# A change to a kernel

A Trainium2 kernel in Tile for eight cores. Each change is traced through the code before it is run; then its result is given, and at the end why.

## The inputs

From the reference program:

~~~python
kernel_name = 'mk_perceiver_d1_seqx_r4_5b818a'
~~~

The reference program's inputs, by name, type and shape, before any split over the cores:

~~~text
x: bfloat16 [2, 256, 256]
ctx_1024: bfloat16 [2, 4096, 256]
L0_xattn_w_q: bfloat16 [256, 1024]
L0_xattn_w_k: bfloat16 [256, 1024]
L0_xattn_w_v: bfloat16 [256, 1024]
L0_xattn_w_o: bfloat16 [1024, 256]
L0_attn_wq: bfloat16 [256, 256]
L0_attn_wk: bfloat16 [256, 256]
L0_attn_wv: bfloat16 [256, 256]
L0_attn_wo: bfloat16 [256, 256]
L0_ffn_Wg: bfloat16 [256, 8]
L0_ffn_bg: bfloat16 [8]
L0_ffn_W1: bfloat16 [8, 256, 256]
L0_ffn_b1: bfloat16 [8, 256]
L0_ffn_W2: bfloat16 [8, 256, 256]
L0_ffn_b2: bfloat16 [8, 256]
~~~

## The kernel

This version passes the check below.

~~~python
import numpy as np
import ml_dtypes
import concourse.bass as bass
import concourse.tile as tile
from concourse import mybir
BF = mybir.dt.bfloat16
F32 = mybir.dt.float32
AF = mybir.ActivationFunctionType
ALU = mybir.AluOpType
AX = mybir.AxisListType
ENG = mybir.EngineType
GROUPS = [list(range(8))]
EPS = 1e-5
BIG = 2.0**100
def input_shard_spec():
    return {}
def kernel(tc, ins, outs):
    nc = tc.nc
    x, ctx = ins["x"], ins["ctx_1024"]
    out = outs[0]
    with (
        tc.sbuf_pool(name="const", bufs=1) as cp,
        tc.sbuf_pool(name="big", bufs=1) as bp,
        tc.sbuf_pool(name="work", bufs=2) as wp,
        tc.sbuf_pool(name="probs", bufs=4) as prp,
    ):
        xs = cp.tile([128, 4, 256], BF, name="xs")
        xt = x[:, :, :].rearrange("b (t p) d -> p (b t) d", p=128)
        ctxT = bp.tile([128, 2, 8192], BF, name="ctxT")
        def load_ctx(c):
            nc.sync.dma_start_transpose(
                out=ctxT[:, :, c * 512 : (c + 1) * 512],
                in_=ctx[c // 8, (c % 8) * 512 : (c % 8 + 1) * 512, :],
            )
        pid = nc.scalar.partition_id()
        nc.sync.dma_start(out=xs[:, 0:2, :], in_=xt[:, 0:2, :])
        load_ctx(0)
        nc.sync.dma_start(out=xs[:, 2:4, :], in_=xt[:, 2:4, :])
        for c in range(1, 16):
            load_ctx(c)
        ident_d = nc.inline_tensor(np.eye(128, dtype=ml_dtypes.bfloat16))
        ident = cp.tile([128, 128], BF, name="ident")
        nc.gpsimd.dma_start(out=ident[:], in_=ident_d[:, :])
        wq = cp.tile([128, 2, 128], BF, name="wq")
        wk = cp.tile([128, 2, 128], BF, name="wk")
        wv = cp.tile([128, 2, 128], BF, name="wv")
        for w_t, w_d in ((wk, "L0_xattn_w_k"), (wq, "L0_xattn_w_q"), (wv, "L0_xattn_w_v")):
            nc.scalar.dma_start(
                out=w_t[:],
                in_=ins[w_d][:, bass.ds(pid * 128, 128)].rearrange("(t p) n -> p t n", p=128),
            )
        x_own = cp.tile([128, 256], BF, name="x_own")
        xv = x[:, :, :].rearrange("b (t q) d -> (b t) q d", q=128)
        for h in range(2):
            for s in range(4):
                nc.scalar.dma_start(
                    out=x_own[h * 64 + s * 16 : h * 64 + (s + 1) * 16, :], in_=xv[s, bass.ds(pid * 16, 16), :]
                )
        pw = cp.tile([128, 2], F32, name="pw")
        nc.vector.memset(pw[:], -0.5)
        eps_t = cp.tile([128, 1], F32, name="eps_t")
        nc.vector.memset(eps_t[:], EPS)
        va = bp.tile([128, 64, 2, 65], BF, name="va")
        nc.gpsimd.memset(va[:, :, :, 64:65], 1.0)
        half_np = np.zeros((128, 8), dtype=np.float32)
        half_np[:64, 0:5] = (1.0, 1.0, 0.0, 0.0, 1.0)
        half_np[64:, 0:5] = (-4.0, 4.0, 2.0, 2.0, 0.0)
        half_d = nc.inline_tensor(half_np)
        hc = cp.tile([128, 8], F32, name="hc")
        nc.gpsimd.dma_start(out=hc[:], in_=half_d[:, :])
        ramp_d = nc.inline_tensor(np.tile(np.arange(8, dtype=np.float32), (64, 1)))
        ramp = cp.tile([64, 8], F32, name="ramp")
        nc.gpsimd.dma_start(out=ramp[:], in_=ramp_d[:, :])
        wg = cp.tile([128, 2, 8], BF, name="wg")
        nc.gpsimd.dma_start(out=wg[:], in_=ins["L0_ffn_Wg"][:, :].rearrange("(t p) e -> p t e", p=128))
        bg = cp.tile([1, 8], BF, name="bg")
        nc.gpsimd.dma_start(out=bg[:], in_=ins["L0_ffn_bg"][:].rearrange("(o e) -> o e", o=1))
        ones1 = cp.tile([1, 64], BF, name="ones1")
        nc.gpsimd.memset(ones1[:], 1.0)
        wn = bp.tile([128, 3, 2, 256], BF, name="wn")
        wo1 = bp.tile([128, 8, 256], BF, name="wo1")
        w1 = bp.tile([128, 16, 256], BF, name="w1")
        w2 = bp.tile([128, 16, 256], BF, name="w2")
        maskb = bp.tile([16, 8, 256], BF, name="maskb")
        b2x = bp.tile([16, 256], BF, name="b2x")
        mask_np = np.zeros((16, 8, 256), dtype=ml_dtypes.bfloat16)
        for e in range(8):
            mask_np[e, e, :] = BIG
        mask_d = nc.inline_tensor(mask_np)
        def after(c, dst):
            nc.gpsimd.tensor_copy(dst, ctxT[: dst.shape[0], 0, c * 512 : c * 512 + 1])
        after(5, wn[:, 0, 0, 0:1])
        for i, n in enumerate(("L0_attn_wq", "L0_attn_wk", "L0_attn_wv")):
            nc.gpsimd.dma_start(out=wn[:, i], in_=ins[n][:, :].rearrange("(t p) d -> p t d", p=128))
        after(14, wo1[:, 0, 0:1])
        nc.gpsimd.dma_start(out=wo1[:], in_=ins["L0_xattn_w_o"][:, :].rearrange("(r p) n -> p r n", p=128))
        after(15, w1[:, 0, 0:1])
        nc.gpsimd.dma_start(out=w1[:], in_=ins["L0_ffn_W1"][:, :, :].rearrange("e (t p) i -> p (e t) i", p=128))
        after(15, w2[:, 0, 0:1])
        nc.gpsimd.dma_start(out=w2[:], in_=ins["L0_ffn_W2"][:, :, :].rearrange("e (t p) i -> p (e t) i", p=128))
        after(15, maskb[:, 0, 0:1])
        nc.gpsimd.dma_start(out=maskb[0:8], in_=mask_d[0:8])
        for e in range(8):
            nc.gpsimd.dma_start(out=maskb[8:16, e, :], in_=ins["L0_ffn_b1"][:, :])
        nc.gpsimd.dma_start(out=b2x[0:8], in_=mask_d[8:16, 0, :])
        nc.gpsimd.dma_start(out=b2x[8:16], in_=ins["L0_ffn_b2"][:, :])
        oT = cp.tile([128, 8, 4, 16], BF, name="oT")
        wqkvT = bp.tile([128, 2, 768], BF, name="wqkvT")
        woT = bp.tile([128, 2, 256], BF, name="woT")
        xc = cp.tile([64, 256], F32, name="xc")
        with tc.psum_pool(name="acc", bufs=1) as accp, tc.psum_pool(name="ps", bufs=3) as pp:
            qT = cp.tile([128, 512], BF, name="qT")
            kT = bp.tile([128, 8192], BF, name="kT")
            xnT = cp.tile([128, 4, 2, 128], BF, name="xnT")
            def queries(b):
                st = wp.tile([128, 2, 6], F32, name="st")
                mv = wp.tile([128, 2, 2], F32, name="mv")
                rs = wp.tile([128, 2], F32, name="rs")
                xn = wp.tile([128, 2, 256], BF, name="xn")
                for t in range(2):
                    nc.vector.bn_stats(st[:, t, :], xs[:, 2 * b + t, :])
                for t in range(2):
                    nc.vector.bn_aggr(mv[:, t, :], st[:, t, :])
                nc.gpsimd.tensor_scalar(rs[:].rearrange("p (t o) -> p t o", o=1), mv[:, :, 1:2], EPS, None, ALU.add)
                nc.gpsimd.tensor_tensor(rs[:], rs[:], pw[:], ALU.pow)
                tp = pp.tile([128, 4, 128], BF, name="tp", tag="sc")
                for t in range(2):
                    nc.vector.tensor_scalar(
                        xn[:, t, :], xs[:, 2 * b + t, :], mv[:, t, 0:1], rs[:, t : t + 1], ALU.subtract, ALU.mult
                    )
                    for d in range(2):
                        nc.tensor.transpose(tp[:, 2 * t + d, :], xn[:, t, d * 128 : (d + 1) * 128], ident[:])
                nc.vector.tensor_copy(xnT[:, 2 * b : 2 * b + 2, :, :], tp[:].rearrange("p (t d) n -> p t d n", t=2))
                qp = pp.tile([128, 256], F32, name="qp", tag="sc")
                for d in range(2):
                    nc.tensor.matmul(qp[:], wq[:, d, :], xnT[:, 2 * b : 2 * b + 2, d, :], start=d == 0, stop=d == 1)
                nc.vector.tensor_copy(qT[:, b * 256 : (b + 1) * 256], qp[:])
            def proj(c):
                kv = pp.tile([128, 2, 512], F32, name="kv", tag="sc")
                sl = slice(c * 512, (c + 1) * 512)
                for d in range(2):
                    nc.tensor.matmul(kv[:, 0, :], wk[:, d, :], ctxT[:, d, sl], start=d == 0, stop=d == 1)
                for t in range(4):
                    for d in range(2):
                        nc.tensor.matmul(
                            kv[:, 1, t * 128 : (t + 1) * 128],
                            ctxT[:, d, c * 512 + t * 128 : c * 512 + (t + 1) * 128],
                            wv[:, d, :],
                            start=d == 0,
                            stop=d == 1,
                        )
                nc.vector.tensor_copy(kT[:, sl], kv[:, 0, :])
                nc.vector.tensor_copy(
                    va[:, c * 4 : (c + 1) * 4, :, 0:64],
                    kv[:, 1, :].rearrange("p (t h e) -> p t h e", t=4, h=2),
                )
            def scores(i):
                b = i // 16
                sc = pp.tile([128, 2, 2, 256], F32, name="sc", tag="sc")
                for t in range(2):
                    k0 = (2 * i + t) * 128
                    for h in range(2):
                        nc.tensor.matmul(
                            sc[:, h, t, :],
                            kT[64 * h : 64 * h + 64, k0 : k0 + 128],
                            qT[64 * h : 64 * h + 64, b * 256 : (b + 1) * 256],
                            start=True,
                            stop=True,
                        )
                pr = prp.tile([128, 2, 2, 256], BF, name="pr")
                nc.scalar.activation(pr[:], sc[:], AF.Exp, scale=0.125)
                return pr
            o_ps = [accp.tile([128, 2, 2, 65], F32, name=f"o_ps{b}") for b in range(2)]
            def attend(i, pr):
                b = i // 16
                for t in range(2):
                    kt = 2 * i + t
                    for qt in range(2):
                        for h in range(2):
                            nc.tensor.matmul(
                                o_ps[b][:, qt, h, :],
                                pr[:, h, t, qt * 128 : (qt + 1) * 128],
                                va[:, kt, h, :],
                                start=(kt % 32 == 0 and qt == 0 and h == 0),
                                stop=kt % 32 == 31,
                                skip_group_check=True,
                            )
            def finish(b):
                rl = wp.tile([128, 2, 2, 1], F32, name="rl")
                on = wp.tile([128, 2, 2, 64], BF, name="on")
                nc.vector.reciprocal(rl[:], o_ps[b][:, :, :, 64:65])
                nc.vector.tensor_tensor(on[:], o_ps[b][:, :, :, 0:64], rl[:].to_broadcast([128, 2, 2, 64]), ALU.mult)
                ot = pp.tile([128, 2, 128], BF, name="ot", tag="sc")
                for t in range(2):
                    nc.tensor.transpose(ot[:, t, :], on[:, t, :, :], ident[:])
                nc.vector.tensor_copy(
                    oT[:, :, 2 * b : 2 * b + 2, :].rearrange("p s t q -> p t s q"),
                    ot[:].rearrange("p t (s q) -> p t s q", s=8),
                )
            wc = bp.tile([128, 3, 2, 256], BF, name="wc")
            scratch = nc.dram_tensor("wc_rows", [768, 256], BF)
            def centre(i):
                for t in range(2):
                    st = wp.tile([128, 6], F32, name="wst")
                    mv = wp.tile([128, 2], F32, name="wmv")
                    nc.vector.bn_stats(st[:], wn[:, i, t, :])
                    nc.vector.bn_aggr(mv[:], st[:])
                    nc.vector.tensor_scalar(wc[:, i, t, :], wn[:, i, t, :], mv[:, 0:1], None, ALU.subtract)
                nc.sync.dma_start(
                    out=scratch[i * 256 : (i + 1) * 256, :].rearrange("(t p) d -> p t d", p=128), in_=wc[:, i]
                )
                nc.sync.dma_start_transpose(
                    out=wqkvT[:, :, i * 256 : (i + 1) * 256], in_=scratch[i * 256 : (i + 1) * 256, :]
                )
            with tc.manual_schedule(engines={ENG.PE, ENG.Activation, ENG.DVE}):
                proj(0)
                queries(0)
                prev = []
                for c in range(16):
                    if c + 1 < 16:
                        proj(c + 1)
                    cur = [(2 * c, scores(2 * c)), (2 * c + 1, scores(2 * c + 1))]
                    for i, pr in prev:
                        attend(i, pr)
                    if c == 2:
                        queries(1)
                    if c in (5, 6, 7):
                        centre(c - 5)
                    if c == 10:
                        st = wp.tile([64, 6], F32, name="xst")
                        mv = wp.tile([64, 2], F32, name="xmv")
                        nc.vector.bn_stats(st[:], x_own[0:64, :])
                        nc.vector.bn_aggr(mv[:], st[:])
                        nc.vector.tensor_scalar(xc[:], x_own[0:64, :], mv[:, 0:1], None, ALU.subtract)
                    if c == 9:
                        finish(0)
                    prev = cur
                for i, pr in prev:
                    attend(i, pr)
                finish(1)
            nc.sync.dma_start_transpose(out=woT[:], in_=ins["L0_attn_wo"][:, :])
        g1 = cp.tile([128, 8, 64], BF, name="g1")
        with tc.collective(replica_groups=GROUPS, shared_outs=[g1[:]], sems=1) as cc:
            inc = cc.remote_dma_broadcast_einops(
                g1[:], oT[:].rearrange("p s t q -> p s (t q)"), remote_sem=cc.sems[0], rearrange="R p S f -> S p R f"
            )
            cc.wait_inc(cc.sems[0], inc, acquire=[g1[:]])
        with tc.psum_pool(name="unit", bufs=3) as up, tc.psum_pool(name="misc", bufs=2) as mp:
            def transpose_64(src, name, copy):
                ps = mp.tile([128, 2, 64], BF, name=name + "_ps", tag="m")
                for d in range(2):
                    nc.tensor.transpose(ps[:, d, :], src[:, d * 128 : (d + 1) * 128], ident[0:64, 0:64])
                t = wp.tile([128, 2, 64], BF, name=name)
                copy(t[:], ps[:])
                return t
            x1p = mp.tile([128, 256], F32, name="x1p", tag="m")
            for r in range(8):
                for h in range(2):
                    nc.tensor.matmul(
                        x1p[64 * h : 64 * h + 64, :], g1[:, r, :], wo1[:, r, :], start=r == 0, stop=r == 7, skip_group_check=True
                    )
            x1c = cp.tile([64, 256], BF, name="x1c")
            nc.vector.tensor_tensor(x1c[:], x1p[0:64, :], xc[:], ALU.add)
            x1 = cp.tile([128, 256], F32, name="x1")
            nc.vector.tensor_tensor(x1[:], x1p[:], x_own[:], ALU.add)
            x1T = transpose_64(x1c, "x1T", nc.scalar.copy)
            st1 = wp.tile([128, 6], F32, name="st1")
            mv1 = wp.tile([128, 2], F32, name="mv1")
            rstd = wp.tile([128, 1], F32, name="rstd")
            nc.vector.bn_stats(st1[:], x1[:])
            nc.vector.bn_aggr(mv1[:], st1[:])
            nc.scalar.activation(rstd[:], mv1[:, 1:2], AF.Sqrt, bias=eps_t[:])
            nc.vector.reciprocal(rstd[:], rstd[:])
            rs0 = wp.tile([128, 1], F32, name="rs0")
            nc.vector.tensor_tensor(rs0[:], rstd[:], hc[:, 0:1], ALU.mult)
            qk = mp.tile([128, 256], F32, name="qk", tag="m")
            for d in range(2):
                for h in range(2):
                    nc.tensor.matmul(
                        qk[64 * h : 64 * h + 64, :],
                        x1T[:, d, :],
                        wqkvT[:, d, h * 256 : (h + 1) * 256],
                        start=d == 0,
                        stop=d == 1,
                        skip_group_check=True,
                    )
            vp = mp.tile([64, 256], F32, name="vp", tag="m")
            for d in range(2):
                nc.tensor.matmul(vp[:], x1T[:, d, :], wqkvT[:, d, 512:768], start=d == 0, stop=d == 1)
            sq = wp.tile([128, 256], F32, name="sq")
            nc.scalar.activation(sq[:], qk[:], AF.Square, scale=rstd[:])
            vn = cp.tile([64, 8, 2, 17], BF, name="vn")
            nc.gpsimd.memset(vn[:, :, :, 16:17], 1.0)
            nc.scalar.mul(vn[:, :, :, 0:16], vp[:].rearrange("p (s j e) -> p s j e", s=8, j=2), rstd[0:64, :])
            nrm = wp.tile([128, 16], F32, name="nrm")
            nc.vector.tensor_reduce(nrm[:], sq[:].rearrange("p (h e) -> p h e", e=16), AX.X, ALU.add)
            beta = wp.tile([128, 16], F32, name="beta")
            coef = wp.tile([128, 16], F32, name="coef")
            nc.vector.tensor_scalar(beta[:], nrm[:], -1.0, None, ALU.add)
            nc.vector.reciprocal(beta[:], beta[:])
            nc.vector.tensor_scalar(coef[:], beta[:], rs0[:], None, ALU.mult)
            aug = cp.tile([128, 4, 8, 16], BF, name="aug")
            nc.gpsimd.memset(aug[:], 0.0)
            bview = beta[:].rearrange("p (s j o) -> p j s o", j=2, o=1)
            for j in range(2):
                nc.vector.tensor_tensor(
                    aug[:, 2 * j, :, :],
                    qk[:].rearrange("p (s j e) -> p j s e", s=8, j=2)[:, j],
                    coef[:].rearrange("p (s j o) -> p j s o", j=2, o=1)[:, j].to_broadcast([128, 8, 16]),
                    ALU.mult,
                )
            nc.gpsimd.tensor_scalar(aug[:, 1::2, :, 0:1], bview, hc[:, 1:2], hc[:, 2:3], ALU.mult, ALU.add)
            nc.gpsimd.tensor_scalar(aug[:, 1::2, :, 1:2], bview, hc[:, 3:4], hc[:, 4:5], ALU.mult, ALU.add)
            at = mp.tile([128, 4, 128], BF, name="at", tag="m")
            for g in range(4):
                nc.tensor.transpose(at[:, g, :], aug[:, g, :, :], ident[:])
            augT = cp.tile([128, 4, 128], BF, name="augT")
            nc.vector.tensor_copy(augT[:], at[:])
            d2 = cp.tile([64, 8, 128], BF, name="d2")
            v2 = cp.tile([128, 4, 34], BF, name="v2")
            with tc.collective(replica_groups=GROUPS, shared_outs=[d2[:], v2[:]], sems=2) as cc:
                inc0 = cc.remote_dma_broadcast_einops(
                    v2[:],
                    vn[:].rearrange("p s j e -> p s (j e)"),
                    remote_sem=cc.sems[0],
                    rearrange="R (s p) S e -> S (R p) s e",
                    sizes={"p": 16},
                )
                inc1 = cc.remote_dma_broadcast_einops(
                    d2[:], augT[:], remote_sem=cc.sems[1], rearrange="R (S p) g e -> S (g p) R e", sizes={"p": 16}
                )
                cc.wait_inc(cc.sems[0], inc0, acquire=[v2[:]])
                cc.wait_inc(cc.sems[1], inc1, acquire=[d2[:]])
            d2v = d2[:].rearrange("p r (c b t q) -> p c b t r q", c=2, b=2, t=2)
            k2 = cp.tile([64, 2, 2, 8, 16], BF, name="k2")
            for b in range(2):
                nc.vector.tensor_copy(k2[:, b], d2v[:, 1, b])
            o2 = mp.tile([128, 4, 2, 17], F32, name="o2", tag="m")
            wgt = {}
            for b in range(2):
                for j in range(2):
                    u = up.tile([128, 2, 256], F32, name="u", tag="u")
                    for t in range(2):
                        nc.tensor.matmul(
                            u[:, t, :],
                            k2[32 * j : 32 * j + 32, b, t, :, :],
                            d2v[32 * j : 32 * j + 32, 0, b],
                            start=True,
                            stop=True,
                        )
                    uf = u[:].rearrange("p t q -> p (t q)")
                    r = bp.tile([128, 512], F32, name=f"r{b}{j}")
                    ss = bp.tile([128, 512], F32, name=f"ss{b}{j}")
                    w = bp.tile([128, 2, 2, 128], BF, name=f"w{b}{j}")
                    if 2 * b + j < 3:
                        nc.scalar.activation(r[:], uf, AF.Relu)
                    else:
                        nc.vector.tensor_scalar(r[:], uf, 0.0, None, ALU.max)
                    nc.vector.scalar_tensor_tensor(ss[:], r[:], 2.0, r[:], ALU.add, ALU.mult)
                    nc.scalar.activation(ss[:], ss[:], AF.Sqrt)
                    nc.vector.scalar_tensor_tensor(
                        w[:].rearrange("p t a q -> p (t a q)"), r[:], 1.0, ss[:], ALU.add, ALU.subtract
                    )
                    wgt[b, j] = w
            for b in range(2):
                for j in range(2):
                    for tq in range(2):
                        for tk in range(2):
                            nc.tensor.matmul(
                                o2[:, 2 * b + tq, j, :],
                                wgt[b, j][:, tk, tq, :],
                                v2[:, 2 * b + tk, j * 17 : (j + 1) * 17],
                                start=tk == 0,
                                stop=tk == 1,
                            )
            r2 = wp.tile([128, 4, 2, 1], F32, name="r2")
            on2 = cp.tile([128, 4, 32], BF, name="on2")
            nc.vector.reciprocal(r2[:], o2[:, :, :, 16:17])
            nc.vector.tensor_tensor(
                on2[:].rearrange("p s (j e) -> p s j e", j=2),
                o2[:, :, :, 0:16],
                r2[:].to_broadcast([128, 4, 2, 16]),
                ALU.mult,
            )
            d3 = cp.tile([64, 8, 32], BF, name="d3")
            with tc.collective(replica_groups=GROUPS, shared_outs=[d3[:]], sems=1) as cc:
                inc = cc.remote_dma_broadcast_einops(
                    d3[:], on2[:], remote_sem=cc.sems[0], rearrange="R (S p) s e -> S (s p) R e", sizes={"p": 16}
                )
                cc.wait_inc(cc.sems[0], inc, acquire=[d3[:]])
            d3T = transpose_64(d3[:].rearrange("p r e -> p (r e)"), "d3T", nc.vector.tensor_copy)
            x2p = mp.tile([128, 256], F32, name="x2p", tag="m")
            for d in range(2):
                for h in range(2):
                    nc.tensor.matmul(
                        x2p[64 * h : 64 * h + 64, :], d3T[:, d, :], woT[:, d, :], start=d == 0, stop=d == 1, skip_group_check=True
                    )
            x2 = cp.tile([128, 256], F32, name="x2")
            nc.vector.tensor_tensor(x2[:], x2p[:], x1[:], ALU.add)
            st2 = wp.tile([64, 6], F32, name="st2")
            mv2 = wp.tile([64, 2], F32, name="mv2")
            sd2 = wp.tile([64, 1], F32, name="sd2")
            xn2 = wp.tile([64, 256], BF, name="xn2")
            nc.vector.bn_stats(st2[:], x2[0:64, :])
            nc.vector.bn_aggr(mv2[:], st2[:])
            nc.scalar.activation(sd2[:], mv2[:, 1:2], AF.Sqrt, bias=eps_t[0:64, :])
            nc.vector.reciprocal(sd2[:], sd2[:])
            nc.vector.tensor_scalar(xn2[:], x2[0:64, :], mv2[:, 0:1], sd2[:], ALU.subtract, ALU.mult)
            xn2T = transpose_64(xn2, "xn2T", nc.vector.tensor_copy)
            with tc.manual_schedule(engines={ENG.PE}):
                lg = mp.tile([64, 8], F32, name="lg", tag="m")
                for d in range(2):
                    nc.tensor.matmul(lg[:], xn2T[:, d, :], wg[:, d, :], start=d == 0, stop=False)
                nc.tensor.matmul(lg[:], ones1[:], bg[:], start=False, stop=True)
                lgs = wp.tile([64, 8], F32, name="lgs")
                nc.vector.tensor_copy(lgs[:], lg[:])
                m8 = wp.tile([64, 8], F32, name="m8")
                i8 = wp.tile([64, 8], mybir.dt.uint32, name="i8")
                nc.vector.max(m8[:], lgs[:])
                nc.vector.max_index(i8[:], m8[:], lgs[:])
                idx = wp.tile([64, 1], F32, name="idx")
                nc.vector.tensor_copy(idx[:], i8[:, 0:1])
                oh = wp.tile([64, 2, 8], BF, name="oh")
                nc.vector.tensor_scalar(oh[:, 1, :], ramp[:], idx[:], None, ALU.is_equal)
                nc.vector.tensor_scalar(oh[:, 0, :], ramp[:], idx[:], -1.0, ALU.not_equal, ALU.mult)
                hps = [up.tile([128, 8, 64], F32, name=f"hp{q}", tag="u") for q in range(2)]
                for e in range(8):
                    for it in range(2):
                        k = 2 * e + it
                        for d in range(2):
                            nc.tensor.matmul(
                                hps[k // 8][:, k % 8, :],
                                w1[:, 2 * e + d, it * 128 : (it + 1) * 128],
                                xn2T[:, d, :],
                                start=k % 8 == 0 and d == 0,
                                stop=False,
                                skip_group_check=True,
                            )
                ohp = mp.tile([16, 64], BF, name="ohp", tag="m")
                nc.tensor.transpose(ohp[:], oh[:].rearrange("p a e -> p (a e)"), ident[0:64, 0:64])
                ohT = wp.tile([16, 64], BF, name="ohT")
                nc.vector.tensor_copy(ohT[:], ohp[:])
                hT = [cp.tile([128, 8, 64], BF, name=f"hT{q}") for q in range(2)]
                for k in range(16):
                    nc.tensor.matmul(
                        hps[k // 8][:, k % 8, :],
                        maskb[:, k // 2, (k % 2) * 128 : (k % 2 + 1) * 128],
                        ohT[:],
                        start=False,
                        stop=True,
                        skip_group_check=True,
                    )
                    if k % 8 == 7:
                        nc.scalar.activation(hT[k // 8][:], hps[k // 8][:], AF.Gelu)
                x2h = cp.tile([128, 128], F32, name="x2h")
                nc.gpsimd.tensor_copy(x2h[0:64, :], x2[0:64, 0:128])
                nc.gpsimd.tensor_copy(x2h[64:128, :], x2[64:128, 128:256])
                y = mp.tile([128, 128], F32, name="y", tag="m")
                for h in range(2):
                    nc.tensor.matmul(
                        y[64 * h : 64 * h + 64, :], ohT[:], b2x[:, h * 128 : (h + 1) * 128], start=True, stop=False, skip_group_check=True
                    )
                for k in range(16):
                    for h in range(2):
                        nc.tensor.matmul(
                            y[64 * h : 64 * h + 64, :],
                            hT[k // 8][:, k % 8, :],
                            w2[:, k, h * 128 : (h + 1) * 128],
                            start=False,
                            stop=k == 15,
                            skip_group_check=True,
                        )
            yo = cp.tile([128, 128], BF, name="yo")
            nc.vector.tensor_tensor(yo[:], y[:], x2h[:], ALU.add)
            fin = cp.tile([128, 8, 128], BF, name="fin")
            with tc.collective(replica_groups=GROUPS, shared_outs=[fin[:]], sems=1) as cc:
                inc = cc.remote_dma_broadcast_einops(
                    fin[:], yo[:], remote_sem=cc.sems[0], repeat="R (t p) f -> S (R p) t f", sizes={"p": 16}
                )
                cc.wait_inc(cc.sems[0], inc, acquire=[fin[:]])
            for h in range(2):
                (nc.sync, nc.scalar)[h].dma_start(
                    out=out[:, :, h * 128 : (h + 1) * 128].rearrange("b (t p) d -> p (b t) d", p=128),
                    in_=fin[:, 4 * h : 4 * h + 4, :],
                )
~~~

## The check

Each version is built for the chip and then run in the instruction-level simulator with its race detector on. The run must end, and the outputs must be finite and agree with the reference within bounds. A version can fail by a data race, a semaphore race, a deadlock, NaN or inf, wrong values, a read of memory that it has not written, or a refusal by the build. The simulator fills memory that was never written with NaN and refuses most reads of bytes that still belong to an earlier tile. Tile gives a tile its slot at its first write; tiles of one tag take their slots in the order in which the code first writes them, while other ready work may be reordered; a deadlock over slots is found when the kernel is built.

## Change 1, to the kernel above

~~~diff
--- before.py
+++ after.py
@@ -56,27 +56,12 @@
                 nc.scalar.dma_start(
                     out=x_own[h * 64 + s * 16 : h * 64 + (s + 1) * 16, :], in_=xv[s, bass.ds(pid * 16, 16), :]
                 )
-        pw = cp.tile([128, 2], F32, name="pw")
+        pw = cp.tile([128, 4], F32, name="pw")
         nc.vector.memset(pw[:], -0.5)
         eps_t = cp.tile([128, 1], F32, name="eps_t")
         nc.vector.memset(eps_t[:], EPS)
         va = bp.tile([128, 64, 2, 65], BF, name="va")
         nc.gpsimd.memset(va[:, :, :, 64:65], 1.0)
-        half_np = np.zeros((128, 8), dtype=np.float32)
-        half_np[:64, 0:5] = (1.0, 1.0, 0.0, 0.0, 1.0)
-        half_np[64:, 0:5] = (-4.0, 4.0, 2.0, 2.0, 0.0)
-        half_d = nc.inline_tensor(half_np)
-        hc = cp.tile([128, 8], F32, name="hc")
-        nc.gpsimd.dma_start(out=hc[:], in_=half_d[:, :])
-        ramp_d = nc.inline_tensor(np.tile(np.arange(8, dtype=np.float32), (64, 1)))
-        ramp = cp.tile([64, 8], F32, name="ramp")
-        nc.gpsimd.dma_start(out=ramp[:], in_=ramp_d[:, :])
-        wg = cp.tile([128, 2, 8], BF, name="wg")
-        nc.gpsimd.dma_start(out=wg[:], in_=ins["L0_ffn_Wg"][:, :].rearrange("(t p) e -> p t e", p=128))
-        bg = cp.tile([1, 8], BF, name="bg")
-        nc.gpsimd.dma_start(out=bg[:], in_=ins["L0_ffn_bg"][:].rearrange("(o e) -> o e", o=1))
-        ones1 = cp.tile([1, 64], BF, name="ones1")
-        nc.gpsimd.memset(ones1[:], 1.0)
         wn = bp.tile([128, 3, 2, 256], BF, name="wn")
         wo1 = bp.tile([128, 8, 256], BF, name="wo1")
         w1 = bp.tile([128, 16, 256], BF, name="w1")
@@ -89,70 +74,61 @@
         mask_d = nc.inline_tensor(mask_np)
         def after(c, dst):
             nc.gpsimd.tensor_copy(dst, ctxT[: dst.shape[0], 0, c * 512 : c * 512 + 1])
-        after(5, wn[:, 0, 0, 0:1])
-        for i, n in enumerate(("L0_attn_wq", "L0_attn_wk", "L0_attn_wv")):
-            nc.gpsimd.dma_start(out=wn[:, i], in_=ins[n][:, :].rearrange("(t p) d -> p t d", p=128))
-        after(14, wo1[:, 0, 0:1])
-        nc.gpsimd.dma_start(out=wo1[:], in_=ins["L0_xattn_w_o"][:, :].rearrange("(r p) n -> p r n", p=128))
-        after(15, w1[:, 0, 0:1])
-        nc.gpsimd.dma_start(out=w1[:], in_=ins["L0_ffn_W1"][:, :, :].rearrange("e (t p) i -> p (e t) i", p=128))
-        after(15, w2[:, 0, 0:1])
-        nc.gpsimd.dma_start(out=w2[:], in_=ins["L0_ffn_W2"][:, :, :].rearrange("e (t p) i -> p (e t) i", p=128))
-        after(15, maskb[:, 0, 0:1])
-        nc.gpsimd.dma_start(out=maskb[0:8], in_=mask_d[0:8])
-        for e in range(8):
-            nc.gpsimd.dma_start(out=maskb[8:16, e, :], in_=ins["L0_ffn_b1"][:, :])
-        nc.gpsimd.dma_start(out=b2x[0:8], in_=mask_d[8:16, 0, :])
-        nc.gpsimd.dma_start(out=b2x[8:16], in_=ins["L0_ffn_b2"][:, :])
         oT = cp.tile([128, 8, 4, 16], BF, name="oT")
         wqkvT = bp.tile([128, 2, 768], BF, name="wqkvT")
         woT = bp.tile([128, 2, 256], BF, name="woT")
         xc = cp.tile([64, 256], F32, name="xc")
-        with tc.psum_pool(name="acc", bufs=1) as accp, tc.psum_pool(name="ps", bufs=3) as pp:
+        with (
+            tc.psum_pool(name="acc", bufs=1) as accp,
+            tc.psum_pool(name="ps", bufs=2) as pp,
+        ):
             qT = cp.tile([128, 512], BF, name="qT")
             kT = bp.tile([128, 8192], BF, name="kT")
             xnT = cp.tile([128, 4, 2, 128], BF, name="xnT")
-            def queries(b):
+            xn = cp.tile([128, 4, 256], BF, name="xn")
+            def normalise(b):
                 st = wp.tile([128, 2, 6], F32, name="st")
                 mv = wp.tile([128, 2, 2], F32, name="mv")
                 rs = wp.tile([128, 2], F32, name="rs")
-                xn = wp.tile([128, 2, 256], BF, name="xn")
                 for t in range(2):
                     nc.vector.bn_stats(st[:, t, :], xs[:, 2 * b + t, :])
                 for t in range(2):
                     nc.vector.bn_aggr(mv[:, t, :], st[:, t, :])
                 nc.gpsimd.tensor_scalar(rs[:].rearrange("p (t o) -> p t o", o=1), mv[:, :, 1:2], EPS, None, ALU.add)
-                nc.gpsimd.tensor_tensor(rs[:], rs[:], pw[:], ALU.pow)
-                tp = pp.tile([128, 4, 128], BF, name="tp", tag="sc")
+                nc.gpsimd.tensor_tensor(rs[:], rs[:], pw[:, 0:2], ALU.pow)
                 for t in range(2):
                     nc.vector.tensor_scalar(
-                        xn[:, t, :], xs[:, 2 * b + t, :], mv[:, t, 0:1], rs[:, t : t + 1], ALU.subtract, ALU.mult
-                    )
+                        xn[:, 2 * b + t, :], xs[:, 2 * b + t, :], mv[:, t, 0:1], rs[:, t : t + 1], ALU.subtract, ALU.mult
+                    )
+            def queries(b):
+                tp = accp.tile([128, 4, 128], BF, name="tp", tag="misc")
+                for t in range(2):
                     for d in range(2):
-                        nc.tensor.transpose(tp[:, 2 * t + d, :], xn[:, t, d * 128 : (d + 1) * 128], ident[:])
+                        nc.tensor.transpose(tp[:, 2 * t + d, :], xn[:, 2 * b + t, d * 128 : (d + 1) * 128], ident[:])
                 nc.vector.tensor_copy(xnT[:, 2 * b : 2 * b + 2, :, :], tp[:].rearrange("p (t d) n -> p t d n", t=2))
-                qp = pp.tile([128, 256], F32, name="qp", tag="sc")
+                qp = accp.tile([128, 256], F32, name="qp", tag="misc")
                 for d in range(2):
                     nc.tensor.matmul(qp[:], wq[:, d, :], xnT[:, 2 * b : 2 * b + 2, d, :], start=d == 0, stop=d == 1)
                 nc.vector.tensor_copy(qT[:, b * 256 : (b + 1) * 256], qp[:])
-            def proj(c):
-                kv = pp.tile([128, 2, 512], F32, name="kv", tag="sc")
+            def proj_k(c, copy):
+                kp = accp.tile([128, 512], F32, name="kp", tag="kp")
                 sl = slice(c * 512, (c + 1) * 512)
                 for d in range(2):
-                    nc.tensor.matmul(kv[:, 0, :], wk[:, d, :], ctxT[:, d, sl], start=d == 0, stop=d == 1)
+                    nc.tensor.matmul(kp[:], wk[:, d, :], ctxT[:, d, sl], start=d == 0, stop=d == 1)
+                copy(kT[:, sl], kp[:])
+            def proj_v(c):
+                vp = accp.tile([128, 4, 128], F32, name="vp", tag="vp")
                 for t in range(4):
                     for d in range(2):
                         nc.tensor.matmul(
-                            kv[:, 1, t * 128 : (t + 1) * 128],
+                            vp[:, t, :],
                             ctxT[:, d, c * 512 + t * 128 : c * 512 + (t + 1) * 128],
                             wv[:, d, :],
                             start=d == 0,
                             stop=d == 1,
                         )
-                nc.vector.tensor_copy(kT[:, sl], kv[:, 0, :])
                 nc.vector.tensor_copy(
-                    va[:, c * 4 : (c + 1) * 4, :, 0:64],
-                    kv[:, 1, :].rearrange("p (t h e) -> p t h e", t=4, h=2),
+                    va[:, c * 4 : (c + 1) * 4, :, 0:64], vp[:].rearrange("p t (h e) -> p t h e", h=2)
                 )
             def scores(i):
                 b = i // 16
@@ -170,29 +146,32 @@
                 pr = prp.tile([128, 2, 2, 256], BF, name="pr")
                 nc.scalar.activation(pr[:], sc[:], AF.Exp, scale=0.125)
                 return pr
-            o_ps = [accp.tile([128, 2, 2, 65], F32, name=f"o_ps{b}") for b in range(2)]
+            acc = {}
             def attend(i, pr):
                 b = i // 16
+                if i % 16 == 0:
+                    acc[b] = accp.tile([128, 2, 2, 65], F32, name="o_ps", tag="acc")
                 for t in range(2):
                     kt = 2 * i + t
                     for qt in range(2):
                         for h in range(2):
                             nc.tensor.matmul(
-                                o_ps[b][:, qt, h, :],
+                                acc[b][:, qt, h, :],
                                 pr[:, h, t, qt * 128 : (qt + 1) * 128],
                                 va[:, kt, h, :],
                                 start=(kt % 32 == 0 and qt == 0 and h == 0),
                                 stop=kt % 32 == 31,
                                 skip_group_check=True,
                             )
-            def finish(b):
+            on = [cp.tile([128, 2, 2, 64], BF, name=f"on{b}") for b in range(2)]
+            def divide(b):
                 rl = wp.tile([128, 2, 2, 1], F32, name="rl")
-                on = wp.tile([128, 2, 2, 64], BF, name="on")
-                nc.vector.reciprocal(rl[:], o_ps[b][:, :, :, 64:65])
-                nc.vector.tensor_tensor(on[:], o_ps[b][:, :, :, 0:64], rl[:].to_broadcast([128, 2, 2, 64]), ALU.mult)
-                ot = pp.tile([128, 2, 128], BF, name="ot", tag="sc")
-                for t in range(2):
-                    nc.tensor.transpose(ot[:, t, :], on[:, t, :, :], ident[:])
+                nc.vector.reciprocal(rl[:], acc[b][:, :, :, 64:65])
+                nc.vector.tensor_tensor(on[b][:], acc[b][:, :, :, 0:64], rl[:].to_broadcast([128, 2, 2, 64]), ALU.mult)
+            def turn(b):
+                ot = accp.tile([128, 2, 128], BF, name="ot", tag="misc")
+                for t in range(2):
+                    nc.tensor.transpose(ot[:, t, :], on[b][:, t, :, :], ident[:])
                 nc.vector.tensor_copy(
                     oT[:, :, 2 * b : 2 * b + 2, :].rearrange("p s t q -> p t s q"),
                     ot[:].rearrange("p t (s q) -> p t s q", s=8),
@@ -212,32 +191,72 @@
                 nc.sync.dma_start_transpose(
                     out=wqkvT[:, :, i * 256 : (i + 1) * 256], in_=scratch[i * 256 : (i + 1) * 256, :]
                 )
-            with tc.manual_schedule(engines={ENG.PE, ENG.Activation, ENG.DVE}):
-                proj(0)
+            with tc.manual_schedule(engines={ENG.PE, ENG.Activation, ENG.DVE, ENG.Pool}):
+                tiny = cp.tile([128, 1], F32, name="tiny")
+                nc.scalar.activation(tiny[:], eps_t[:], AF.Exp)
+                normalise(0)
+                proj_k(0, nc.scalar.copy)
                 queries(0)
+                proj_v(0)
+                normalise(1)
+                half_np = np.zeros((128, 8), dtype=np.float32)
+                half_np[:64, 0:5] = (1.0, 1.0, 0.0, 0.0, 1.0)
+                half_np[64:, 0:5] = (-4.0, 4.0, 2.0, 2.0, 0.0)
+                half_d = nc.inline_tensor(half_np)
+                hc = cp.tile([128, 8], F32, name="hc")
+                nc.gpsimd.dma_start(out=hc[:], in_=half_d[:, :])
+                ramp_d = nc.inline_tensor(np.tile(np.arange(8, dtype=np.float32), (64, 1)))
+                ramp = cp.tile([64, 8], F32, name="ramp")
+                nc.gpsimd.dma_start(out=ramp[:], in_=ramp_d[:, :])
+                wg = cp.tile([128, 2, 8], BF, name="wg")
+                nc.gpsimd.dma_start(out=wg[:], in_=ins["L0_ffn_Wg"][:, :].rearrange("(t p) e -> p t e", p=128))
+                bg = cp.tile([1, 8], BF, name="bg")
+                nc.gpsimd.dma_start(out=bg[:], in_=ins["L0_ffn_bg"][:].rearrange("(o e) -> o e", o=1))
+                ones1 = cp.tile([1, 64], BF, name="ones1")
+                nc.gpsimd.memset(ones1[:], 1.0)
+                after(5, wn[:, 0, 0, 0:1])
+                for i, n in enumerate(("L0_attn_wq", "L0_attn_wk", "L0_attn_wv")):
+                    nc.gpsimd.dma_start(out=wn[:, i], in_=ins[n][:, :].rearrange("(t p) d -> p t d", p=128))
+                after(14, wo1[:, 0, 0:1])
+                nc.gpsimd.dma_start(out=wo1[:], in_=ins["L0_xattn_w_o"][:, :].rearrange("(r p) n -> p r n", p=128))
+                after(15, w1[:, 0, 0:1])
+                nc.gpsimd.dma_start(out=w1[:], in_=ins["L0_ffn_W1"][:, :, :].rearrange("e (t p) i -> p (e t) i", p=128))
+                after(15, w2[:, 0, 0:1])
+                nc.gpsimd.dma_start(out=w2[:], in_=ins["L0_ffn_W2"][:, :, :].rearrange("e (t p) i -> p (e t) i", p=128))
+                after(15, maskb[:, 0, 0:1])
+                nc.gpsimd.dma_start(out=maskb[0:8], in_=mask_d[0:8])
+                for e in range(8):
+                    nc.gpsimd.dma_start(out=maskb[8:16, e, :], in_=ins["L0_ffn_b1"][:, :])
+                nc.gpsimd.dma_start(out=b2x[0:8], in_=mask_d[8:16, 0, :])
+                nc.gpsimd.dma_start(out=b2x[8:16], in_=ins["L0_ffn_b2"][:, :])
                 prev = []
                 for c in range(16):
                     if c + 1 < 16:
-                        proj(c + 1)
+                        proj_k(c + 1, nc.scalar.copy if c == 0 else nc.vector.tensor_copy)
+                        proj_v(c + 1)
                     cur = [(2 * c, scores(2 * c)), (2 * c + 1, scores(2 * c + 1))]
                     for i, pr in prev:
                         attend(i, pr)
                     if c == 2:
                         queries(1)
-                    if c in (5, 6, 7):
-                        centre(c - 5)
-                    if c == 10:
+                    if c in (10, 11, 12):
+                        centre(c - 10)
+                    if c == 13:
                         st = wp.tile([64, 6], F32, name="xst")
                         mv = wp.tile([64, 2], F32, name="xmv")
                         nc.vector.bn_stats(st[:], x_own[0:64, :])
                         nc.vector.bn_aggr(mv[:], st[:])
                         nc.vector.tensor_scalar(xc[:], x_own[0:64, :], mv[:, 0:1], None, ALU.subtract)
+                    if c == 8:
+                        divide(0)
                     if c == 9:
-                        finish(0)
+                        turn(0)
                     prev = cur
+                nc.scalar.activation(tiny[:], eps_t[:], AF.Sqrt)
                 for i, pr in prev:
                     attend(i, pr)
-                finish(1)
+                divide(1)
+                turn(1)
             nc.sync.dma_start_transpose(out=woT[:], in_=ins["L0_attn_wo"][:, :])
         g1 = cp.tile([128, 8, 64], BF, name="g1")
         with tc.collective(replica_groups=GROUPS, shared_outs=[g1[:]], sems=1) as cc:
@@ -245,7 +264,7 @@
                 g1[:], oT[:].rearrange("p s t q -> p s (t q)"), remote_sem=cc.sems[0], rearrange="R p S f -> S p R f"
             )
             cc.wait_inc(cc.sems[0], inc, acquire=[g1[:]])
-        with tc.psum_pool(name="unit", bufs=3) as up, tc.psum_pool(name="misc", bufs=2) as mp:
+        with tc.psum_pool(name="unit", bufs=4) as up, tc.psum_pool(name="misc", bufs=4) as mp:
             def transpose_64(src, name, copy):
                 ps = mp.tile([128, 2, 64], BF, name=name + "_ps", tag="m")
                 for d in range(2):
@@ -332,43 +351,52 @@
                 cc.wait_inc(cc.sems[0], inc0, acquire=[v2[:]])
                 cc.wait_inc(cc.sems[1], inc1, acquire=[d2[:]])
             d2v = d2[:].rearrange("p r (c b t q) -> p c b t r q", c=2, b=2, t=2)
-            k2 = cp.tile([64, 2, 2, 8, 16], BF, name="k2")
-            for b in range(2):
-                nc.vector.tensor_copy(k2[:, b], d2v[:, 1, b])
+            k2 = [cp.tile([64, 2, 8, 16], BF, name=f"k2_{b}") for b in range(2)]
+            nc.vector.tensor_copy(k2[0][:], d2v[:, 1, 0])
+            nc.gpsimd.tensor_copy(k2[1][:], d2v[:, 1, 1])
             o2 = mp.tile([128, 4, 2, 17], F32, name="o2", tag="m")
-            wgt = {}
-            for b in range(2):
-                for j in range(2):
-                    u = up.tile([128, 2, 256], F32, name="u", tag="u")
-                    for t in range(2):
-                        nc.tensor.matmul(
-                            u[:, t, :],
-                            k2[32 * j : 32 * j + 32, b, t, :, :],
-                            d2v[32 * j : 32 * j + 32, 0, b],
-                            start=True,
-                            stop=True,
-                        )
-                    uf = u[:].rearrange("p t q -> p (t q)")
-                    r = bp.tile([128, 512], F32, name=f"r{b}{j}")
-                    ss = bp.tile([128, 512], F32, name=f"ss{b}{j}")
-                    w = bp.tile([128, 2, 2, 128], BF, name=f"w{b}{j}")
-                    if 2 * b + j < 3:
-                        nc.scalar.activation(r[:], uf, AF.Relu)
-                    else:
-                        nc.vector.tensor_scalar(r[:], uf, 0.0, None, ALU.max)
-                    nc.vector.scalar_tensor_tensor(ss[:], r[:], 2.0, r[:], ALU.add, ALU.mult)
-                    nc.scalar.activation(ss[:], ss[:], AF.Sqrt)
-                    nc.vector.scalar_tensor_tensor(
-                        w[:].rearrange("p t a q -> p (t a q)"), r[:], 1.0, ss[:], ALU.add, ALU.subtract
-                    )
-                    wgt[b, j] = w
+            us, rr, ss, wgt = [], [], [], []
+            for n in range(4):
+                b, j = n // 2, n % 2
+                u = up.tile([128, 2, 256], F32, name="u", tag="u")
+                for t in range(2):
+                    nc.tensor.matmul(
+                        u[:, t, :],
+                        k2[b][32 * j : 32 * j + 32, t, :, :],
+                        d2v[32 * j : 32 * j + 32, 0, b],
+                        start=True,
+                        stop=True,
+                    )
+                us.append(u[:].rearrange("p t q -> p (t q)"))
+                rr.append(bp.tile([128, 512], F32, name=f"cm{n}"))
+                ss.append(bp.tile([128, 512], F32, name=f"rt{n}"))
+                wgt.append(bp.tile([128, 2, 2, 128], BF, name=f"wgt{n}"))
+            def clamp_a(n):
+                nc.scalar.activation(rr[n][:], us[n], AF.Relu)
+            def clamp_v(n):
+                nc.vector.tensor_scalar(rr[n][:], us[n], 0.0, None, ALU.max)
+            def square(n):
+                nc.vector.scalar_tensor_tensor(ss[n][:], rr[n][:], 2.0, rr[n][:], ALU.add, ALU.mult)
+            def root(n):
+                nc.scalar.activation(ss[n][:], ss[n][:], AF.Sqrt)
+            def weight(n):
+                nc.vector.scalar_tensor_tensor(
+                    wgt[n][:].rearrange("p t a q -> p (t a q)"), rr[n][:], 1.0, ss[n][:], ALU.add, ALU.subtract
+                )
+            with tc.manual_schedule(engines={ENG.Activation, ENG.DVE}):
+                for f, n in (
+                    (clamp_v, 0), (clamp_a, 1), (clamp_a, 2), (square, 0), (clamp_a, 3), (square, 1), (root, 0),
+                    (square, 2), (root, 1), (square, 3), (root, 2), (root, 3),
+                    (weight, 0), (weight, 1), (weight, 2), (weight, 3),
+                ):
+                    f(n)
             for b in range(2):
                 for j in range(2):
                     for tq in range(2):
                         for tk in range(2):
                             nc.tensor.matmul(
                                 o2[:, 2 * b + tq, j, :],
-                                wgt[b, j][:, tk, tq, :],
+                                wgt[2 * b + j][:, tk, tq, :],
                                 v2[:, 2 * b + tk, j * 17 : (j + 1) * 17],
                                 start=tk == 0,
                                 stop=tk == 1,
@@ -412,12 +440,10 @@
                 for d in range(2):
                     nc.tensor.matmul(lg[:], xn2T[:, d, :], wg[:, d, :], start=d == 0, stop=False)
                 nc.tensor.matmul(lg[:], ones1[:], bg[:], start=False, stop=True)
-                lgs = wp.tile([64, 8], F32, name="lgs")
-                nc.vector.tensor_copy(lgs[:], lg[:])
                 m8 = wp.tile([64, 8], F32, name="m8")
                 i8 = wp.tile([64, 8], mybir.dt.uint32, name="i8")
-                nc.vector.max(m8[:], lgs[:])
-                nc.vector.max_index(i8[:], m8[:], lgs[:])
+                nc.vector.max(m8[:], lg[:])
+                nc.vector.max_index(i8[:], m8[:], lg[:])
                 idx = wp.tile([64, 1], F32, name="idx")
                 nc.vector.tensor_copy(idx[:], i8[:, 0:1])
                 oh = wp.tile([64, 2, 8], BF, name="oh")
@@ -427,6 +453,11 @@
                 for e in range(8):
                     for it in range(2):
                         k = 2 * e + it
+                        if k == 12:
+                            ohp = mp.tile([16, 64], BF, name="ohp", tag="m")
+                            nc.tensor.transpose(ohp[:], oh[:].rearrange("p a e -> p (a e)"), ident[0:64, 0:64])
+                            ohT = wp.tile([16, 64], BF, name="ohT")
+                            nc.vector.tensor_copy(ohT[:], ohp[:])
                         for d in range(2):
                             nc.tensor.matmul(
                                 hps[k // 8][:, k % 8, :],
@@ -436,10 +467,6 @@
                                 stop=False,
                                 skip_group_check=True,
                             )
-                ohp = mp.tile([16, 64], BF, name="ohp", tag="m")
-                nc.tensor.transpose(ohp[:], oh[:].rearrange("p a e -> p (a e)"), ident[0:64, 0:64])
-                ohT = wp.tile([16, 64], BF, name="ohT")
-                nc.vector.tensor_copy(ohT[:], ohp[:])
                 hT = [cp.tile([128, 8, 64], BF, name=f"hT{q}") for q in range(2)]
                 for k in range(16):
                     nc.tensor.matmul(
@@ -472,14 +499,16 @@
                         )
             yo = cp.tile([128, 128], BF, name="yo")
             nc.vector.tensor_tensor(yo[:], y[:], x2h[:], ALU.add)
-            fin = cp.tile([128, 8, 128], BF, name="fin")
+            fin = cp.tile([128, 4, 256], BF, name="fin")
             with tc.collective(replica_groups=GROUPS, shared_outs=[fin[:]], sems=1) as cc:
-                inc = cc.remote_dma_broadcast_einops(
-                    fin[:], yo[:], remote_sem=cc.sems[0], repeat="R (t p) f -> S (R p) t f", sizes={"p": 16}
-                )
+                inc = 0
+                for h in range(2):
+                    inc += cc.remote_dma_broadcast_einops(
+                        fin[:, :, h * 128 : (h + 1) * 128],
+                        yo[64 * h : 64 * h + 64, :],
+                        remote_sem=cc.sems[0],
+                        repeat="R (s p) f -> S (R p) s f",
+                        sizes={"p": 16},
+                    )
                 cc.wait_inc(cc.sems[0], inc, acquire=[fin[:]])
-            for h in range(2):
-                (nc.sync, nc.scalar)[h].dma_start(
-                    out=out[:, :, h * 128 : (h + 1) * 128].rearrange("b (t p) d -> p (b t) d", p=128),
-                    in_=fin[:, 4 * h : 4 * h + 4, :],
-                )
+            nc.sync.dma_start(out=out[:, :, :].rearrange("b (t p) d -> p (b t) d", p=128), in_=fin[:])
~~~

### Trace

1. The hunks in order, without judgement.
 - `pw` grows to [128, 4]; the `hc`, `ramp`, `wg`, `bg`, `ones1` block and the `after`/weight loads move down into the first `tc.manual_schedule`.
 - PSUM: `ps` falls from 3 to 2 bufs; `acc` (bufs=1) gains tags `misc`, `kp`, `vp`, `acc`.
 - `queries` splits into `normalise`/`queries`; `xn` becomes one `cp` tile [128, 4, 256].
 - `proj` splits into `proj_k`/`proj_v`; `o_ps` becomes tag `acc`, one slot for both batches; `finish` splits into `divide`/`turn` with `on0`, `on1`.
 - The schedule also pins `ENG.Pool`; `tiny` gets an Exp and later a Sqrt; `centre` moves to c=10..12 and `xc` to c=13.
 - `unit` and `misc` pools get 4 bufs each; `k2` becomes two tiles, one copied by GpSimd; the clamp/square/root/weight chain is reordered under a manual schedule.
 - `lgs` is removed; the `ohp` transpose moves to k==12; `fin` becomes [128, 4, 256], filled by two broadcasts on one semaphore; one output DMA remains.

2. PSUM space, first phase. `sc` is [128,2,2,256] F32 = 4096 bytes, two banks, times 2 bufs = 4 banks. `kp` 512×4 = 2048, one bank; `vp` 4×128×4 = 2048, one; `acc` 260×4 = 1040, one; `misc` holds `tp` 1024, `qp` 1024, `ot` 512, one. The total is 8 of the 8 banks that the Trainium skill's PSUM page gives. In the second phase `u` and `hp` are 2048 bytes, 4 slots; the widest `m` tile is 1024 bytes, 4 slots. That is again 8. Both fit exactly.

3. Does the single `acc` slot deadlock? At trip c the attends are for 2(c-1) and 2(c-1)+1. At c=1, `attend(0)` makes `acc[0]`. At c=8, `attend(14)` and `attend(15)` finish batch 0, then `if c == 8: divide(0)` reads it on DVE. At c=9, `attend(16)` makes `acc[1]`, whose first write waits for `divide(0)`. DVE has only the kT/va copies of earlier trips in front of that divide, and their matmuls precede c=9 on PE. At the end `attend(30)`, `attend(31)`, then `divide(1)`. No cycle. The start flag falls on kt=32, qt=0, h=0, so the bank's bits are cleared again; the other three slices then overwrite.

4. The `misc` slot: first writes go tp0, qp0, tp1, qp1, ot0, ot1. PE issues tp0's transposes, then `qp[:]`, which waits for DVE's `xnT` copy of tp0; DVE reaches that copy after `normalise(0)` only. `queries(1)` at c=2 waits on the `qT` copy, long past. `turn(0)` at c=9 needs `on[0]`, from c=8. No tile waits on work behind it.

5. `kp` and `vp`, one slot each. Before the loop: `proj_k(0, nc.scalar.copy)`, `queries(0)`, `proj_v(0)`. At c=0, `proj_k(1)` waits for ACT's copy of kp0; ACT has only the `tiny` Exp in front. `proj_v(1)` waits for DVE's copy of vp0. DVE then runs `normalise(1)`, which waits on Pool's add and pow; Pool has nothing of the loop in front of those. Middle trip c=7: `proj_k(8)` waits for the copy of kp7, issued at c=6. Last, c=15: no projection. The order closes. In `vp` the four t groups run one after another, each complete before the next start clears bits, so data already summed survives.

6. `sc` with 2 slots: `scores(2c)` waits for the Exp of `scores(2c-2)`. That Exp needs a `pr` slot; with four slots it reuses that of tile 2c-6, attended at trip c-2, already ahead on PE. `scores(2c)`'s own Exp reuses 2c-4, attended at trip c-1. No cycle.

7. Does pinning Pool block anything? Pool order is `normalise(0)`'s two ops, `normalise(1)`'s two, the small DMAs, `after(5, ...)`, the wn DMAs, `after(14, ...)`, `after(15, ...)` and the rest. The copies wait for ctx loads on the SP queue, which wait for no Pool work. `centre(0)` at c=10 needs wn, issued ahead of `after(14)`. If Pool sits on chunk 15, nothing in the loop needs later Pool work. `ident`, wanted by `queries(0)`, is a DMA outside the block with no dependency. The early copy into `wn[:, 0, 0, 0:1]` and the DMA over it are both traced, so Tile orders them.

8. Names and first writers. `hc`, `ramp`, `wg`, `bg`, `ones1` are plain function locals, written in the block and read in the second phase. `xn[:, 2 * b + t, :]` is written by `normalise(b)`, both called before trip 0, and read by `queries(b)`. `acc[b]` is filled in `attend`. `pw[:, 0:2]` matches `rs`. `tiny` reads `eps_t`, memset earlier; Exp and Sqrt of 1e-5 are finite and nobody reads the result.

9. Operands of the copies: `vp[:].rearrange("p t (h e) -> p t h e", h=2)` is [128,4,2,64], equal to the `va` slice. `nc.scalar.copy` from PSUM F32 into SBUF BF is legal; the skill lets ScalarE read PSUM. Column 64 of `va` still comes from the memset.

10. The unit phase. `d2v[:, 1, 1]` is [64,2,8,16] like `k2[1]`; GpSimd touches only SBUF there. The matmul uses `k2[b][32 * j : 32 * j + 32, t, :, :]`, 128 columns, against 256 moving columns. Row tiles j=0 and j=1 write different `u` tiles. The skill warns of different row tiles in one bank; four slots give four banks, so that does not arise.

11. The manual chain: DVE clamp0, sq0, sq1, sq2, sq3, weights; ACT clamp1, clamp2, clamp3, root0..root3. sq1 needs clamp1, ahead on ACT; root0 needs sq0; sq3 needs clamp3, which precedes every root; weights need all roots. Acyclic, and each `us[n]` keeps its own slot. `wgt[2 * b + j]` matches n = 2b+j. The arithmetic is the old one.

12. Gate: `nc.vector.max(m8[:], lg[:])` and `max_index` have `lg` as the PSUM tensor; `m8` is in SBUF. The skill allows one PSUM input and exempts that find-index pair besides. At k=12 the transpose of `oh` sits between hp1 matmuls; `ohp` is in an `m` bank, so the bits it clears are not hp1's. `oh` depends only on `lg`, issued earlier. `ohT` exists before the mask matmuls.

13. Final exchange. `yo[64h + 16s + p]` goes to `fin[16R + p, s, 128h + f]`; the shape is 128×4×128 per half. `x_own` was loaded as `h * 64 + s * 16` from `xv[s, pid*16...]`, so s is the (b t) block and 16R+p the row in it. The single output DMA uses `"b (t p) d -> p (b t) d"`, the same indices, all 256 columns written.

14. Can the one semaphore be met too early? `inc +=` adds both expected counts and the single `wait_inc` asks for the sum. The skill warns about an intermediate count met by a later DMA's increments; here no intermediate value is awaited, and the sum needs every increment. That `inc` adds as a number is not shown by a printed line; it is the one builder point left open.

15. SBUF growth: `xn` and `on` move from two `wp` slots to equal bytes in `cp`, `lgs` goes, `tiny` is small. No sum is needed.

16. Weighing: no fault was found. The riskiest new access is `attend(16)` writing the slot that held batch 0; `if c == 8: divide(0)` comes after `attend(15)` and before it, which closes it. Second is the shared semaphore of the final exchange, closed by waiting for the sum. The forecast is a pass.

Verdict before the run: it passes the check (chance of passing: 85 in 100).

### Result

The version passed the check.

## Why change 1 passed

A near version deadlocked:

~~~text
concourse.bass_interp.DeadlockException: Deadlock detected!
Tile w1_1126 (needed by I-1154, InstTensorScalarPtr from kernel.py::383) is waiting for a slot of tag 'w1' (without tag= or offset=, a tile's tag is its name) of pool 'big' (bufs=1); all of that tag's slots are held by w1_154.
If the tiles on a line above must be live at the same time, raise bufs= for their tag or give some of them another tag.
Core 0, ins I-1155, InstTensorScalarPtr from kernel.py::383 deadlocked waiting for instruction I-1154, InstTensorScalarPtr from kernel.py::383 to start in instruction I-1155
[cut]
~~~

From that version to this one:

~~~diff
--- before.py
+++ after.py
@@ -369,7 +369,7 @@
                     )
                 us.append(u[:].rearrange("p t q -> p (t q)"))
-                rr.append(bp.tile([128, 512], F32, name=f"r{n}"))
-                ss.append(bp.tile([128, 512], F32, name=f"ss{n}"))
-                wgt.append(bp.tile([128, 2, 2, 128], BF, name=f"w{n}"))
+                rr.append(bp.tile([128, 512], F32, name=f"cm{n}"))
+                ss.append(bp.tile([128, 512], F32, name=f"rt{n}"))
+                wgt.append(bp.tile([128, 2, 2, 128], BF, name=f"wgt{n}"))
             def clamp_a(n):
                 nc.scalar.activation(rr[n][:], us[n], AF.Relu)
~~~

The place most easily broken is the name of a unit-phase tile. `bp` has `bufs=1`, and the message states the rule that a tile's tag is its name unless `tag=` or `offset=` is given. `bp` already holds `w1 = bp.tile([128, 16, 256], BF, name="w1")` and `w2`, the FFN weights: `w1` is read until the `hps` matmuls and `w2` until the `y` matmuls.

The change flattens the old names `f"w{b}{j}"` (w00, w01, w10, w11), which met neither tag, to an index n = 0..3. In the near version `name=f"w{n}"` made `w1` and `w2` at n = 1 and 2. The message shows it: `w1_1126`, needed by I-1154, waits for tag `w1` of pool `big`, held by `w1_154`. I-1154 is likely `weight(1)`, the first write of that tile.

`w1_154` is freed only after the `hps` matmuls. Those need `xn2T`, which comes through `x2`, `d3`, `on2` and `o2` from `wgt`, so the wait closes on itself. I-1155 waits behind I-1154.

In this version `name=f"wgt{n}"` gives four tags that no other `bp` tile carries. The same would have met `w2` at n = 2 (not run). `cm{n}` and `rt{n}` replace names that met no other `bp` tag, so those two renames are not what cured it.

On a chip. No chip run of this version is shown, and a pass in the simulator leaves that open.

The trace in hindsight. The forecast was right, but no step tests the tags of `wgt{n}` in `bp`; step 11 calls the chain "Acyclic" from data, engine order and the `us` slots without looking at the slots of the `bp` tiles, and step 16 ranks the `acc` slot and the shared semaphore as the risks. The slot work of steps 3 to 6 holds.

False words, step 2's apart:
- Step 2, "the widest `m` tile is 1024 bytes", stands: `o2` is 4×2×17×4 = 544, still one bank.
- Step 3, "only the kT/va copies of earlier trips": both `normalise` calls, the copies of both `queries` calls and trip 8's own copies also precede `divide(0)`.
- Step 5, "ACT has only the `tiny` Exp in front": eleven `nc.scalar.dma_start` loads are written earlier too.
- Step 12, "depends only on `lg`": `oh` reads `ramp` as well.

The result settles step 14's doubt about `inc +=`.

To carry over. When a change renames tiles built from an f-string in a pool with `bufs=1`, expand every name and compare it with the names of the long-lived tiles in that pool, since an equal name means a shared slot.
